# A change to a kernel

A Trainium2 kernel in raw Bass. Each change is traced through the code before it is run; then its result is given, and at the end why.

## The kernel

This version passes the check below. Parts that the changes do not touch are left out, as marked.

~~~python
import numpy as np
import concourse.bass as bass
from concourse import mybir
from concourse.alu_op_type import AluOpType as ALU
from contextlib import ExitStack
F32 = mybir.dt.float32
I32 = mybir.dt.int32
ACT = mybir.ActivationFunctionType
AX = mybir.AxisListType
DS = bass.DynSlice
B, C, CM, H, W = 2, 192, 180, 96, 96
HW = H * W
NG, TAPS, CG = 10, 9, 18
NT = HW // 128
WIN = 8
NWIN = 13
NCK = -(-NG * TAPS * CG // 128)
FAR = 3.0
# ... lines 19 to 25 stand in the diff
    def __init__(self, nc, name):
        self.nc, self.name, self.ctx, self.n = nc, name, ExitStack(), 0
        self.cell, self.turn = None, 0
    def __enter__(self):
        self.ctx.__enter__()
        return self
    def __exit__(self, *a):
        return self.ctx.__exit__(*a)
    def _name(self, kind):
        self.n += 1
        return f"{self.name}_{kind}{self.n}"
    def sb(self, shape, dt=F32):
        return self.ctx.enter_context(self.nc.sbuf_tensor(self._name("t"), shape, dt))
    def ps(self, shape):
        return self.ctx.enter_context(self.nc.psum_tensor(self._name("p"), shape, F32))
    def sem(self):
        return self.ctx.enter_context(self.nc.semaphore(self._name("s")))
    def sems(self, n):
        return [self.sem() for _ in range(n)]
    def tick(self, eng, sem):
        if self.cell is None:
            self.cell = self.sb([1, 16])
        self.turn = (self.turn + 1) % 16
        eng.memset(self.cell[:, self.turn:self.turn + 1], 0.0).then_inc(sem, 1)
    def block(self):
        return self.nc.Block()
class Shared:
    def __init__(self, tensors):
        self.d, self.n = dict(tensors), 0
    def fresh(self, name):
        self.n += 1
        return f"{name}{self.n}"
def group_norm_terms(nc, k, ST, nseg, GN):
    with Phase(nc, k.fresh("gn")) as p:
        MV = p.sb([HC, 4, 2])
        MG = p.sb([HC, 4])
        D = p.sb([HC, 4])
        Q = p.sb([HC, 4])
        V = p.sb([HC, 4])
        PM = p.ps([HC, 512])
        PV = p.ps([HC, 512])
        s_v, s_mv, s_m, s_q, s_var, s_e, s_sd = p.sems(7)
        with p.block() as blk:
            @blk.vector
            def _(e):
                for i in range(4):
                    ins = e.bn_aggr(MV[:, i, :], ST[:, i, 0:nseg, :])
                ins.then_inc(s_mv, 1)
                e.wait_ge(s_m, 1).then_inc(s_m, -1)
                e.tensor_copy(MG[:, :], PM[:, 0:4]).then_inc(s_v, 1)
                e.wait_ge(s_v, 1).then_inc(s_v, -1)
                e.tensor_tensor(D[:, :], MV[:, :, 0], MG[:, :], ALU.subtract).then_inc(s_v, 1)
                e.wait_ge(s_v, 1).then_inc(s_v, -1)
                e.tensor_tensor(D[:, :], D[:, :], D[:, :], ALU.mult).then_inc(s_v, 1)
                e.wait_ge(s_v, 1).then_inc(s_v, -1)
                e.tensor_tensor(Q[:, :], D[:, :], MV[:, :, 1], ALU.add).then_inc(s_q, 1)
                e.wait_ge(s_var, 1).then_inc(s_var, -1)
                e.tensor_scalar(V[:, :], PV[:, 0:4], EPS, None, ALU.add).then_inc(s_e, 1)
                e.wait_ge(s_sd, 1).then_inc(s_sd, -1)
                e.reciprocal(GN[:, :, 0], V[:, :]).then_inc(s_v, 1)
                e.wait_ge(s_v, 1).then_inc(s_v, -1)
                e.scalar_tensor_tensor(out=GN[:, :, 1], in0=MG[:, :], scalar=-1.0, in1=GN[:, :, 0],
                                       op0=ALU.mult, op1=ALU.mult)
            @blk.tensor
            def _(e):
                e.wait_ge(s_mv, 1).then_inc(s_mv, -1)
                e.matmul(PM[:, 0:4], k.G6[:, :], MV[:, :, 0], start=True, stop=True).then_inc(s_m, 1)
                e.wait_ge(s_q, 1).then_inc(s_q, -1)
                e.matmul(PV[:, 0:4], k.G6[:, :], Q[:, :], start=True, stop=True).then_inc(s_var, 1)
            @blk.scalar
            def _(e):
                e.wait_ge(s_e, 1).then_inc(s_e, -1)
                e.activation(V[:, :], V[:, :], ACT.Sqrt).then_inc(s_sd, 1)
# ... lines 99 to 109 left out
def first_norm_and_projections(nc, k):
# ... lines 111 to 113 left out
    with Phase(nc, "in") as p:
        X = p.sb([HC, 4, HW])
        ST = p.sb([HC, 4, 18, 6])
        GN = p.sb([HC, 4, 2])
# ... lines 118 to 135 left out
        BR = p.sb([HM, 2])
        BO = p.sb([HM, 4])
# ... lines 138 to 161 left out
        with p.block() as blk:
            @blk.sync
            def _(e):
# ... lines 165 to 170 left out
                for s in s_wr:
                    e.sem_inc(s, 1)
# ... lines 173 to 190 left out
            def _(e):
                def norm(c):
                    b, r = chunks[c]
                    for ch in range(2):
                        e.activation(XN[:, c % 2, ch, :], X[:, 2 * b + ch, r * NP:(r + 1) * NP], ACT.Identity,
                                     bias=GN[:, 2 * b + ch, 1:2], scale=GN[:, 2 * b + ch, 0:1]).then_inc(s_xn, 1)
                e.wait_ge(s_wr[0], 1).then_inc(s_wr[0], -1)
                norm(0)
                for c in range(N):
# ... lines 200 to 202 left out
                    for h in range(2):
                        e.activation(XR[:, c % 2, h, :], PB[:, h, 0:NP], ACT.Identity,
                                     bias=BR[:, h:h + 1]).then_inc(s_xr, 1)
                    e.wait_ge(s_cy, 1).then_inc(s_cy, -1)
                    for h in range(2):
                        e.activation(SY[:, c % 2, h, :], PC[:, 2 + h, 0:NP], ACT.Identity,
                                     bias=BO[:, 2 + h:3 + h]).then_inc(s_sy, 1)
# ... lines 210 to 248 left out
            def _(e):
                e.memset(Z[:, :, :], 0.0).then_inc(s_z, 1)
                for q in range(2):
                    e.sem_inc(s_st1[q], 16)
                    e.sem_inc(s_sx[q], 32)
                    e.sem_inc(s_st2[q], 16)
                e.sem_inc(s_pt, 1)
                e.wait_ge(s_wr[2], 1).then_inc(s_wr[2], -1)
                for i in range(2):
                    e.tensor_tensor(BO[:, i:i + 1], BO[:, i:i + 1], KX[:, :], ALU.add).then_inc(s_v, 1)
                e.wait_ge(s_v, 2).then_inc(s_v, -2)
                for c in range(N):
# ... lines 261 to 266 left out
                    for h in range(2):
                        ins = e.scalar_tensor_tensor(out=SX[:, q, h, :], in0=PC[:, h, 0:NP], scalar=BO[:, h:h + 1],
                                                     in1=PXR[:, :], op0=ALU.add, op1=ALU.add)
# ... lines 270 to 275 left out
                    p.tick(e, s_pt)
# ... lines 277 to 288 left out
                for i, (m, a) in enumerate(((NWIN - 1.0, 1.0), (-1.0, 1.0), (2.0, 0.0), (float(NT * NWIN), 0.0))):
                    e.tensor_scalar(FL[:, 4 + i:5 + i], FL[:, 2:3], m, a, ALU.mult, ALU.add).then_inc(s_v, 1)
# ... lines 291 to 297 left out
def sample_and_convolve(nc, k):
# ... lines 299 to 308 left out
    with Phase(nc, "dc") as p:
# ... lines 310 to 339 left out
        with p.block() as blk:
            @blk.sync
            def _(e):
# ... lines 343 to 345 left out
                for s in s_wr:
                    e.sem_inc(s, 1)
                e.sem_inc(s_free, RP)
# ... lines 349 to 381 left out
            def _(e):
                e.wait_ge(s_wr[0], 1).then_inc(s_wr[0], -1)
                def hats(m):
# ... lines 385 to 387 left out
                    e.activation(HX[:, q, u, :], HX[:, q, u, :], ACT.Abs, bias=QX[:, 0:1]).then_inc(s_ab, 1)
                    e.wait_ge(s_ab, 1).then_inc(s_ab, -1)
                    e.activation(HX[:, q, u, :], HX[:, q, u, :], ACT.Relu, bias=1.0, scale=-1.0).then_inc(s_hx, 1)
                def row_weights(i, step):
# ... lines 392 to 398 left out
                    else:
                        e.wait_ge(s_va2, 1).then_inc(s_va2, -1)
                        e.activation(HY[:, i, o, :], V[:, o, :], ACT.Relu, bias=1.0, scale=-1.0).then_inc(s_hy, 1)
# ... lines 402 to 424 left out
            def _(e):
# ... lines 426 to 445 left out
                for m in range(2, LEAD):
                    e.wait_ge(s_pt, 1).then_inc(s_pt, -1)
                    if m % 2:
                        e.sem_inc(s_free, 1)
# ... lines 450 to 482 left out
            def _(e):
                def halve(n):
                    z = Zt[:, n % 4, :].rearrange("p (t m) -> p t m", t=TAPS)
                    if n >= 2:
                        if n % 2:
                            e.wait_ge(s_sum, 1).then_inc(s_sum, -1)
                            e.sem_inc(s_va, 2)
# ... lines 490 to 492 left out
                    e.tensor_tensor(z[:, :, 0:HALF], z[:, :, 0:HALF], z[:, :, HALF:2 * HALF], ALU.add)\
# ... lines 494 to 502 left out
            def _(e):
                e.sem_inc(s_st[0], 16)
                e.sem_inc(s_hyf, 2)
                e.sem_inc(s_ff, 1)
# ... lines 507 to 509 left out
                def rows(i, s):
# ... lines 511 to 513 left out
                    e.tensor_tensor(V[:, o, :], OYT[:, i % 2, o].unsqueeze(2).to_broadcast([128, CM // 4, WIN]),
                                    TAB[:, i, 0:WIN].unsqueeze(1).to_broadcast([128, CM // 4, WIN]), ALU.add)\
                        .then_inc(s_rw, 1)
                def add_up(b, i, conv):
                    e.wait_ge(s_f, 1).then_inc(s_f, -1)
                    total = k.SUM[:, b, conv, :]
                    e.tensor_tensor(total, total, PF[:, conv * CM:(conv + 1) * CM], ALU.add)
                    a = ACC[:, i, conv, :]
                    e.scalar_tensor_tensor(out=a, in0=a, scalar=TAB[:, i, WIN:WIN + 1],
                                           in1=PF[:, conv * CM:(conv + 1) * CM], op0=ALU.mult, op1=ALU.add).then_inc(s_ff, 1)
# ... lines 524 to 536 left out
                def weigh(n):
# ... lines 538 to 542 left out
                    e.tensor_tensor(
# ... lines 544 to 546 left out
                        ALU.mult).then_inc(s_z, 1)
                    if j == NB - 1:
                        p.tick(e, s_hyf)
                def quarter(n):
                    e.wait_ge(s_half, 2).then_inc(s_half, -2)
                    z = Zt[:, n % 4:n % 4 + 2, :].rearrange("p s (t m) -> p (s t) m", t=TAPS)
                    e.tensor_tensor(ZQ[:, n // 2 % 2, :, :], z[:, :, 0:2 * CG], z[:, :, 2 * CG:4 * CG], ALU.add)\
                        .then_inc(s_qt, 2)
                def sum_rows(n):
# ... lines 556 to 558 left out
                    e.tensor_tensor(VA[:, n // NG % 2, g * LEN:(g + 2) * LEN].rearrange("p (t i) -> p t i", i=CG),
                                    z[:, :, 0:CG], z[:, :, CG:2 * CG], ALU.add).then_inc(s_sum, 1)
# ... lines 561 to 576 left out
                p.tick(e, s_pt)
                weigh(1)
                p.tick(e, s_pt)
                weigh(2)
                p.tick(e, s_pt)
                quarter(0)
                weigh(3)
                p.tick(e, s_pt)
                sum_rows(0)
                weigh(4)
                p.tick(e, s_pt)
# ... lines 588 to 596 left out
def mix_and_expand(nc, k):
# ... lines 598 to 602 left out
    with Phase(nc, "mx") as p:
# ... lines 604 to 623 left out
        (s_w, s_o1, s_mean, s_v, s_fa, s_l, s_lx, s_ex, s_at, s_ab, s_bb, s_g0, s_g1, s_pe, s_xo, s_bn) = p.sems(16)
# ... lines 625 to 627 left out
        with p.block() as blk:
# ... lines 629 to 647 left out
            def _(e):
# ... lines 649 to 656 left out
                for c in range(N):
# ... lines 658 to 661 left out
                    for h in range(2):
                        ins = e.activation(G0[:, q, h, :].rearrange("p (y x) -> p y x", x=128), FB[:, c % RF, :, h, :],
                                           ACT.Identity, bias=BB[:, b, h:h + 1], scale=AT[:, b, 1:2])
# ... lines 665 to 699 left out
            def _(e):
# ... lines 701 to 708 left out
                chained(e.scalar_tensor_tensor(out=MN[:, :, :], in0=PL[:, 0:8].rearrange("p (b i) -> p b i", b=B),
                                               scalar=1.0 / HW, in1=BD[:, :].unsqueeze(1).to_broadcast([HM, B, 4]),
                                               op0=ALU.mult, op1=ALU.add))
                e.tensor_tensor(FA[:, :, :], MN[:, :, 0:2], MN[:, :, 2:4], ALU.add).then_inc(s_fa, 1)
                e.wait_ge(s_l, 1)
                chained(e.tensor_tensor(L[:, :, :], PL[0:1, 8:12].rearrange("p (b i) -> p b i", b=B),
                                        BA[:, :].unsqueeze(1).to_broadcast([1, B, 2]), ALU.add))
                chained(e.tensor_reduce(LM[:, :], L[:, :, :], AX.X, ALU.max))
                e.tensor_tensor(L[:, :, :], L[:, :, :], LM[:, :].unsqueeze(2).to_broadcast([1, B, 2]), ALU.subtract)\
                    .then_inc(s_lx, 1)
                e.wait_ge(s_ex, 1)
                chained(e.tensor_reduce(LM[:, :], L[:, :, :], AX.X, ALU.add))
                chained(e.reciprocal(LM[:, :], LM[:, :]))
                e.tensor_tensor(L[:, :, :], L[:, :, :], LM[:, :].unsqueeze(2).to_broadcast([1, B, 2]), ALU.mult)\
# ... lines 723 to 725 left out
                for b in range(B):
                    chained(e.tensor_scalar(BB[:, b, :], BD[:, 0:2], AT[:, b, 1:2], None, ALU.mult))
                    chained(e.scalar_tensor_tensor(out=BB[:, b, :], in0=BD[:, 2:4], scalar=AT[:, b, 0:1],
                                                   in1=BB[:, b, :], op0=ALU.mult, op1=ALU.add))
                p.tick(e, s_bb)
                def mix(c):
# ... lines 732 to 735 left out
                    for h in range(2):
                        ins = e.scalar_tensor_tensor(out=G1[:, q, h, :].rearrange("p (y x) -> p y x", x=128),
                                                     in0=FB[:, c % RF, :, 2 + h, :], scalar=AT[:, b, 0:1],
                                                     in1=G0[:, q, h, :].rearrange("p (y x) -> p y x", x=128),
                                                     op0=ALU.mult, op1=ALU.add)
                    ins.then_inc(s_g1, 1)
                def expand(c):
# ... lines 743 to 747 left out
                    for m in range(2):
                        e.scalar_tensor_tensor(out=XO[:, q, m, :], in0=PE[c % 3][:, m, 0:NP], scalar=BE[:, m:m + 1],
                                               in1=XI[:, c % RF, m, :], op0=ALU.add, op1=ALU.add).then_inc(s_xo, 1)
# ... lines 751 to 775 left out
def edges_and_merge(nc, k):
# ... lines 777 to 780 left out
    with Phase(nc, "ed") as p:
        GN = p.sb([HC, 4, 2])
# ... lines 783 to 792 left out
        s_w, s_v, s_z, s_xn, s_t, s_e, s_pe, s_xo, s_bf, s_tf, s_x1f = p.sems(11)
# ... lines 794 to 803 left out
        with p.block() as blk:
            @blk.sync
            def _(e):
# ... lines 807 to 809 left out
                for s in s_wr:
                    e.sem_inc(s, 1)
# ... lines 812 to 827 left out
            def _(e):
                e.wait_ge(s_z, 1).then_inc(s_z, -1)
                for b in range(B):
                    if b:
                        e.wait_ge(s_bf, 1).then_inc(s_bf, -1)
                    for i in range(4):
                        e.wait_ge(s_x1[i], 16).then_inc(s_x1[i], -16)
                        for h in range(2):
                            e.activation(XPv[:, h, 1 + i * QR:1 + (i + 1) * QR, 1:1 + W],
                                         X1[:, h, i * QR * W:(i + 1) * QR * W].rearrange("p (y x) -> p y x", x=W),
                                         ACT.Identity, bias=GN[:, 2 * b + h, 1:2],
                                         scale=GN[:, 2 * b + h, 0:1]).then_inc(s_xn, 1)
            @blk.gpsimd
            def _(e):
                e.memset(XP[:, :, :], 0.0).then_inc(s_z, 1)
                for c, (b, r) in enumerate(chunks):
# ... lines 844 to 850 left out
                    for h in range(2):
                        e.tensor_tensor(tile(T1, q, h), at(r, -1, 0, h), at(r, 1, 0, h), ALU.add)
                        ins = e.tensor_tensor(tile(T2, q, h), at(r, 0, -1, h), at(r, 0, 1, h), ALU.add)
# ... lines 854 to 866 left out
            def _(e):
                e.wait_ge(s_wr[1], 1).then_inc(s_wr[1], -1)
                def merge(c):
# ... lines 870 to 874 left out
                    for m in range(2):
                        e.scalar_tensor_tensor(out=XO[:, q, m, :], in0=PE[q][:, m, 0:NP], scalar=BM[:, m:m + 1],
                                               in1=X1[:, m, r * NP:(r + 1) * NP],
                                               op0=ALU.add, op1=ALU.add).then_inc(s_v, 1)
# ... lines 879 to 882 left out
                for c, (b, r) in enumerate(chunks):
                    q = c % 2
                    e.wait_ge(s_t, 1).then_inc(s_t, -1)
                    for h in range(2):
                        e.tensor_tensor(T1[:, q, h, :], T1[:, q, h, :], T2[:, q, h, :], ALU.add).then_inc(s_v, 1)
                    e.wait_ge(s_v, 2).then_inc(s_v, -2)
                    for h in range(2):
                        ins = e.scalar_tensor_tensor(out=tile(E, q, h), in0=at(r, 0, 0, h), scalar=5.0,
                                                     in1=tile(T1, q, h), op0=ALU.mult, op1=ALU.subtract)
                    ins.then_inc(s_e, 1)
                    if c + 2 < len(chunks):
                        p.tick(e, s_tf)
                    if r == NCH - 1 and b + 1 < B:
                        p.tick(e, s_bf)
                    if r >= 1:
                        merge(c - 1)
                    if r == NCH - 1:
                        merge(c)
                        if b + 1 < B:
                            p.tick(e, s_x1f)
def wkv(nc, k):
    T = 512
# ... lines 905 to 908 left out
    RKV, RX, RE, REV = 3, 2, 3, 4
    yf_v = k.d["yfd"].rearrange("b h p n -> b (h p) n")
    yb_v = k.d["ybd"].rearrange("b h p n -> b (h p) n")
    with Phase(nc, "wk") as p:
        GN = p.sb([HC, 4, 2])
# ... lines 914 to 921 left out
        EE = p.sb([128, RE, 3, T])
# ... lines 923 to 929 left out
        PP = [p.ps([128, 2, T]) for _ in range(2)]
        PA = p.ps([128, 3, T])
        PW = p.ps([128, T])
        (s_w, s_z, s_ew, s_cst, s_xn, s_mm, s_kv, s_o, s_d0, s_act, s_b2, s_e, s_a2, s_co, s_cp, s_b2v, s_ev, s_pq,
# ... lines 934 to 941 left out
        with p.block() as blk:
# ... lines 943 to 997 left out
            def _(e):
# ... lines 999 to 1006 left out
                def norm(n):
# ... lines 1008 to 1011 left out
                    for d in range(2):
                        for h in range(2):
                            x = XI[:, q, 2 * d + h, ::-1] if d else XI[:, q, 2 * d + h, :]
                            ins = e.activation(XN[:, q, 2 * d + h, :], x, ACT.Identity,
                                               bias=GN[:, 2 * b + h, 1:2], scale=GN[:, 2 * b + h, 0:1])
                    ins.then_inc(s_xn, 1)
                def unload(n, i):
# ... lines 1019 to 1023 left out
                    e.activation(KV[:, q, 2 * i:2 * i + 2, :], PP[(3 * n + i) % 2][:, :, :], ACT.Copy).then_inc(s_kv, 1)
# ... lines 1025 to 1028 left out
                for n in range(N + 1):
                    q, b = n % 2, n % 2
                    if n < N:
# ... lines 1032 to 1035 left out
                        for j in range(3):
                            e.activation(B2[:, q, j, :], D0[:, j, :], ACT.Relu, bias=WD[:, j:j + 1], scale=-1.0)\
                                .then_inc(*own())
                        e.wait_ge(s_act, seen[0])
                        e.activation(B2[:, q, :, :], B2[:, q, :, :], ACT.Exp, scale=-1.0).then_inc(s_b2, 1)
# ... lines 1041 to 1046 left out
                        for j in range(3):
                            e.activation(EE[:, n % RE, j, :], D0[:, j, :], ACT.Relu, bias=U[:, j:j + 1], scale=-1.0)\
                                .then_inc(*own())
                        e.wait_ge(s_act, seen[0])
                        e.activation(EE[:, n % RE, :, :], EE[:, n % RE, :, :], ACT.Exp, bias=CT[:, 0:1], scale=-1.0)\
# ... lines 1052 to 1054 left out
                        for j in range(3):
                            e.activation(D0[:, j, :], D0[:, j, :], ACT.Relu, bias=EW[:, j:j + 1]).then_inc(*own())
# ... lines 1057 to 1060 left out
                    if n >= 1:
                        m = n - 1
                        e.wait_ge(s_t3, m + 1)
                        e.activation(EE[:, m % RE, :, :], EE[:, m % RE, :, :], ACT.Ln).then_inc(*own())
                        e.wait_ge(s_act, seen[0])
                        e.activation(EE[:, m % RE, :, :], EE[:, m % RE, :, :], ACT.Exp, scale=-1.0).then_inc(s_r, 1)
# ... lines 1067 to 1072 left out
            def _(e):
                e.wait_ge(s_w, 16 * 14)
                for n in range(NF):
                    q = n % RX
                    e.wait_ge(s_xn, n + 1)
                    for t in range(6):
# ... lines 1079 to 1082 left out
                        dst = PP[g % 2][:, t % 2, :]
# ... lines 1084 to 1094 left out
            def _(e):
# ... lines 1096 to 1098 left out
                for n in range(N + 1):
                    if n >= 1:
# ... lines 1101 to 1106 left out
                        e.tensor_tensor(EV[:, m % REV, :, :], EE[:, m % RE, :, :], values(m), ALU.mult).then_inc(s_ev, 1)
                    if n < N:
# ... lines 1109 to 1112 left out
                        e.wait_ge(s_b2, n + 1)
                        if n >= 2:
                            e.wait_ge(s_pq, 6 * (n - 1))
                        e.tensor_tensor(B2V[:, n % 2, :, :], B2[:, n % 2, :, :], values(n), ALU.mult).then_inc(s_b2v, 1)
            @blk.vector
            def _(e):
# ... lines 1119 to 1122 left out
                e.tensor_scalar(WD[:, :], EW[:, :], -1.0, None, ALU.mult).then_inc(s_cst, 1)
                e.tensor_scalar(PW[:, 0:3], EW[:, :], -1.0, None, ALU.mult).then_inc(s_cst, 1)
                e.tensor_scalar(U[:, :], U[:, :], -1.0, TOP, ALU.mult, ALU.add).then_inc(s_cst, 1)
                e.wait_ge(s_cst, 6)
                def maxima(n):
# ... lines 1128 to 1134 left out
                    for j in range(3):
                        key = KV[:, q, j, ::-1] if n >= NF else KV[:, q, j, :]
                        e.tensor_tensor_scan(S[:, b, 0, j, 1:T + 1], PW[:, j:j + 1].to_broadcast([128, T]), key,
                                             S[:, b, 0, j, 0:1], ALU.add, ALU.max).then_inc(s_o, 1)
# ... lines 1139 to 1142 left out
                    e.tensor_tensor(D0[:, :, :], keys, S[:, b, 0, :, 0:T], ALU.subtract).then_inc(s_d0, 1)
                def sums(n):
# ... lines 1145 to 1149 left out
                    for i, src in ((2, B2), (1, B2V)):
                        for j in range(3):
                            e.tensor_tensor_scan(S[:, b, i, j, 1:T + 1], PA[:, j, :], src[:, q, j, :],
                                                 S[:, b, i, j, 0:1], ALU.mult, ALU.add).then_inc(s_pq, 1)
                    e.wait_ge(s_ev, n + 1)
                    e.wait_ge(s_pq, 6 * n + 6)
                    e.tensor_tensor(EE[:, n % RE, :, :], EE[:, n % RE, :, :], S[:, b, 2, :, 0:T], ALU.add)\
                        .then_inc(s_t3, 1)
                    e.tensor_tensor(EV[:, n % REV, :, :], EV[:, n % REV, :, :], S[:, b, 1, :, 0:T], ALU.add)\
                        .then_inc(s_t1, 1)
                def divide(n):
                    e.wait_ge(s_r, n + 1)
                    e.wait_ge(s_t1, n + 1)
                    e.tensor_tensor(EV[:, n % REV, :, :], EV[:, n % REV, :, :], EE[:, n % RE, :, :], ALU.mult)\
# ... lines 1164 to 1171 left out
        with p.block() as blk:
            @blk.sync
            def _(e):
                for s, total in ((s_w, 16 * 14), (s_z, 1), (s_ew, 1), (s_cst, 6), (s_xn, NF), (s_mm, 3 * NF), (s_kv, 3 * NF),
                                 (s_o, 3 * N), (s_d0, N), (s_b2, N), (s_e, N), (s_a2, N), (s_co, N), (s_cp, N),
# ... lines 1177 to 1185 left out
def gate_and_project(nc, k):
    T = 512
# ... lines 1188 to 1190 left out
    with Phase(nc, "gp") as p:
        GN = p.sb([HC, 4, 2])
# ... lines 1193 to 1205 left out
        GB = p.sb([HC, 2, 2])
# ... lines 1207 to 1212 left out
        (s_w, s_xn, s_r, s_sg, s_s, s_h, s_m, s_d, s_sq, s_var, s_ln, s_rs, s_hn, s_af, s_po, s_xo, s_bn, s_ep) = p.sems(18)
# ... lines 1214 to 1216 left out
        with p.block() as blk:
# ... lines 1218 to 1246 left out
            def _(e):
                def norm(n):
# ... lines 1249 to 1252 left out
                    for h in range(2):
                        ins = e.activation(XN[:, n % R2, h, :], XI[:, n % RX, h, :], ACT.Identity,
                                           bias=GN[:, 2 * b + h, 1:2], scale=GN[:, 2 * b + h, 0:1])
# ... lines 1256 to 1266 left out
                def spread(n):
# ... lines 1268 to 1270 left out
                    e.activation(RS[:, n % 3, :], PV[n % 2][:, :], ACT.Ln, bias=EP[:, 0:1]).then_inc(s_ln, 1)
                    e.wait_ge(s_ln, n + 1)
                    e.activation(RS[:, n % 3, :], RS[:, n % 3, :], ACT.Exp, scale=-0.5).then_inc(s_rs, 1)
                def affine(n):
                    e.wait_ge(s_hn, n + 1)
                    for h in range(2):
                        ins = e.activation(HN[:, n % 3, h, :], HN[:, n % 3, h, :], ACT.Identity,
                                           bias=GB[:, h, 1:2], scale=GB[:, h, 0:1])
# ... lines 1279 to 1332 left out
            def _(e):
                for n in range(N):
                    e.wait_ge(s_yy[n % RY], 32 * (n // RY + 1))
                    e.tensor_tensor(YF[:, n % RY, :, :], YF[:, n % RY, :, :], YB[:, n % RY, :, ::-1], ALU.add)\
                        .then_inc(s_s, 1)
            @blk.vector
            def _(e):
                e.memset(EP[:, :], EPS).then_inc(s_ep, 1)
                def put(n):
                    q = n % R2
                    e.wait_ge(s_po, n + 1)
                    if n >= R2:
                        e.wait_ge(s_st[q], 16 * (n // R2))
                    e.tensor_tensor(XO[:, q, :, :], PO[:, :, :], XI[:, n % RX, :, :], ALU.add).then_inc(s_xo, 1)
                def statistics(n):
                    e.wait_ge(s_xo, n + 1)
                    for m in range(2):
                        ins = e.bn_stats(k.ST2[:, 2 * (n // NCH) + m, n % NCH, :], XO[:, n % R2, m, :])
                    ins.then_inc(s_bn, 1)
                def scale(n):
                    e.wait_ge(s_rs, n + 1)
                    if n >= 3:
                        e.wait_ge(s_po, n - 2)
                    e.tensor_tensor(HN[:, n % 3, :, :], HH[:, n % 5, :, :],
                                    RS[:, n % 3, :].unsqueeze(1).to_broadcast([HC, 2, T]), ALU.mult).then_inc(s_hn, 1)
                def gate(n):
                    e.wait_ge(s_s, n + 1)
                    e.wait_ge(s_sg, n + 1)
                    e.scalar_tensor_tensor(out=HH[:, n % 5, :, :], in0=YF[:, n % RY, :, :], scalar=0.5,
                                           in1=SG[:, n % R2, :, :], op0=ALU.mult, op1=ALU.mult).then_inc(s_h, 1)
                def centre(n):
                    e.wait_ge(s_m, n + 1)
                    e.tensor_tensor(HH[:, n % 5, :, :], HH[:, n % 5, :, :],
                                    PM[n % 2][:, :].unsqueeze(1).to_broadcast([HC, 2, T]), ALU.subtract).then_inc(s_d, 1)
                for i in range(N + 4):
                    if 3 <= i < N + 3:
                        scale(i - 3)
                    if i < N:
                        gate(i)
                    if 4 <= i:
                        put(i - 4)
                    if 1 <= i <= N:
                        centre(i - 1)
                    if 4 <= i:
                        statistics(i - 4)
        with p.block() as blk:
            @blk.sync
            def _(e):
                for s, total in ((s_w, 64), (s_xn, N), (s_r, N), (s_sg, N), (s_s, N), (s_h, N), (s_m, N), (s_d, N),
                                 (s_sq, N), (s_var, N), (s_ln, N), (s_rs, N), (s_hn, N), (s_af, N), (s_po, N), (s_xo, N),
                                 (s_bn, N), (s_ep, 1)):
                    e.wait_ge(s, total).then_inc(s, -total)
                for q in range(RX):
                    e.wait_ge(s_xi[q], 16 * (N // RX)).then_inc(s_xi[q], -16 * (N // RX))
                for q in range(RY):
                    e.wait_ge(s_yy[q], 32 * (N // RY)).then_inc(s_yy[q], -32 * (N // RY))
                for q in range(R2):
                    e.wait_ge(s_st[q], 16 * (N // R2)).then_inc(s_st[q], -16 * (N // R2))
DI = 2 * C
ND = DI // 128
RK = 12
NS = 16
def mamba_inputs(nc, k):
    T = 512
    NCH = HW // T
    with Phase(nc, "mi") as p:
        GN = p.sb([HC, 4, 2])
        group_norm_terms(nc, k, k.ST2, 18, GN)
        XI = p.sb([HC, 3, 2, T])
        XN = p.sb([HC, 3, 2, T])
        XH = p.sb([128, 2, ND, T + 3])
        CV = p.sb([128, 2, ND, T])
        XV = p.sb([128, 2, ND, T])
        SZ = p.sb([128, 2, ND, T])
# ... lines 1407 to 1413 stand in the diff
        WI = p.sb([HC, 2, 2 * DI])
        WX = p.sb([128, ND, RK + 2 * NS])
        WT = p.sb([RK, DI])
        CW = p.sb([128, ND, 4])
        CB = p.sb([128, ND])
        BT = p.sb([128, ND])
        PX = p.ps([128, ND, T])
        PZ = p.ps([128, ND, T])
        PD = p.ps([RK + 2 * NS, T])
        (s_w, s_v, s_va, s_lt, s_xn, s_px, s_pz, s_xh, s_cv, s_xv, s_zf, s_pd, s_xd, s_sx, s_dt, s_df, s_ex,
         s_ln, s_clip, s_so, s_fe, s_b2) = p.sems(22)
        s_wr = p.sems(3)
        s_xi = p.sems(3)
        s_sxv, s_ssz, s_sxd, s_sdl = (p.sems(2) for _ in range(4))
        N = B * NCH
        def flat(t, q):
            return t[:, q, :, :].rearrange("p d t -> p (d t)")
        def cols(dram, n):
            b, t0 = n // NCH, n % NCH * T
            return dram[b, :, t0:t0 + T].rearrange("(d p) t -> p d t", p=128)
        with p.block() as blk:
            @blk.sync
            def _(e):
                for dst, src in ((WI[:, :, :], k.d["w_inT"].rearrange("(h p) o -> p h o", p=HC)),
                                 (WX[:, :, :], k.d["w_xT"].rearrange("(d p) o -> p d o", p=128)),
                                 (WT[:, :], k.d["w_dtT"]), (CW[:, :, :], k.d["conv_wT"]),
                                 (CB[:, :], k.d["conv_bT"]), (BT[:, :], k.d["b_dtT"])):
                    e.dma_start(dst, src).then_inc(s_w, 16)
                e.wait_ge(s_w, 96).then_inc(s_w, -96)
                for s in s_wr:
                    e.sem_inc(s, 1)
                def load(n):
                    b, t0 = n // NCH, n % NCH * T
                    e.dma_start(XI[:, n % 3, :, :], k.d["x3"][b, :, :, t0:t0 + T].rearrange("h p n -> p h n"))\
                        .then_inc(s_xi[n % 3], 16)
                for n in range(3):
                    load(n)
                for n in range(N + 3):
                    q = n % 2
                    if n >= 3:
                        e.wait_ge(s_so, 1).then_inc(s_so, -1)
                        e.dma_start(cols(k.d["dld"], n - 3), DL[:, (n - 3) % 2, :, :]).then_inc(s_sdl[(n - 3) % 2], 16)
                    if n < N:
                        e.wait_ge(s_sx, 1).then_inc(s_sx, -1)
                        b, t0 = n // NCH, n % NCH * T
                        e.dma_start(cols(k.d["xvd"], n), XV[:, q, :, :]).then_inc(s_sxv[q], 16)
                        e.dma_start(k.d["bcd"][b, :, t0:t0 + T], XD[RK:, q, :]).then_inc(s_sxd[q], 16)
                    m = n - 1 if n < N else n - 2
                    if 0 <= m and n != N and n <= N + 1:
                        e.dma_start(cols(k.d["szd"], m), SZ[:, m % 2, :, :]).then_inc(s_ssz[m % 2], 16)
                    if n + 3 < N:
                        load(n + 3)
            @blk.scalar
            def _(e):
                e.wait_ge(s_wr[0], 1).then_inc(s_wr[0], -1)
                for q in range(2):
                    e.sem_inc(s_ssz[q], 16)
                    e.sem_inc(s_sxv[q], 16)
                    e.sem_inc(s_sdl[q], 16)
                def norm(n):
                    b = n // NCH
                    e.wait_ge(s_xi[n % 3], 16).then_inc(s_xi[n % 3], -16)
                    for h in range(2):
                        ins = e.activation(XN[:, n % 3, h, :], XI[:, n % 3, h, :], ACT.Identity,
                                           bias=GN[:, 2 * b + h, 1:2], scale=GN[:, 2 * b + h, 0:1])
                    ins.then_inc(s_xn, 1)
                def fill(n):
                    e.wait_ge(s_px, 1).then_inc(s_px, -1)
                    e.activation(XH[:, n % 2, :, 3:T + 3], PX[:, :, :], ACT.Copy).then_inc(s_xh, 1)
                norm(0)
                fill(0)
# ... lines 1485 to 1491 stand in the diff
                        e.wait_ge(s_pz, 1).then_inc(s_pz, -1)
                        e.wait_ge(s_ssz[r], 16).then_inc(s_ssz[r], -16)
                        e.activation(SZ[:, r, :, :], PZ[:, :, :], ACT.Silu).then_inc(s_zf, 1)
                    if n < N:
                        e.wait_ge(s_cv, 1).then_inc(s_cv, -1)
                        e.wait_ge(s_sxv[q], 16).then_inc(s_sxv[q], -16)
                        e.activation(XV[:, q, :, :], CV[:, q, :, :], ACT.Silu).then_inc(s_xv, 1)
                    if n + 1 < N:
                        fill(n + 1)
                    if n >= 1:
                        e.preload_act_table_set("natural_log_exp_and_others")
                    if 1 <= n <= N:
                        e.wait_ge(s_dt, 1).then_inc(s_dt, -1)
                        e.wait_ge(s_fe, 1).then_inc(s_fe, -1)
                        for d in range(ND):
                            e.activation(XS[:, (n - 1) % 3, d, :], PZ[:, d, :], ACT.Relu, bias=BT[:, d:d + 1])
                        for d in range(ND):
                            ins = e.activation(EE[:, r, d, :], PZ[:, d, :], ACT.Abs, bias=BT[:, d:d + 1])
                        ins.then_inc(s_va, 1)
                        e.wait_ge(s_va, 1).then_inc(s_va, -1)
                        e.sem_inc(s_df, 1)
                        e.activation(EE[:, r, :, :], EE[:, r, :, :], ACT.Exp, scale=-1.0).then_inc(s_va, 1)
                        e.wait_ge(s_va, 1).then_inc(s_va, -1)
                        e.sem_inc(s_ex, 1)
# ... lines 1516 to 1522 stand in the diff
                    e.wait_ge(s_ssz[q], 16).then_inc(s_ssz[q], -16)
                    e.wait_ge(s_sxv[q], 16).then_inc(s_sxv[q], -16)
                    e.wait_ge(s_sdl[q], 16).then_inc(s_sdl[q], -16)
            @blk.tensor
            def _(e):
                e.wait_ge(s_wr[1], 1).then_inc(s_wr[1], -1)
                def inner(n, P_, first, sem):
                    for d in range(ND):
                        for h in range(2):
                            o = first + d * 128
                            ins = e.matmul(P_[:, d, :], WI[:, h, o:o + 128], XN[:, n % 3, h, :],
                                           start=(h == 0), stop=(h == 1))
                    ins.then_inc(sem, 1)
                e.wait_ge(s_xn, 1).then_inc(s_xn, -1)
                inner(0, PX, 0, s_px)
                for n in range(N + 1):
                    if n + 1 < N:
                        e.wait_ge(s_xn, 1).then_inc(s_xn, -1)
                        inner(n + 1, PX, 0, s_px)
                    if n >= 1:
                        e.wait_ge(s_xd, 1).then_inc(s_xd, -1)
                        e.wait_ge(s_zf, 1).then_inc(s_zf, -1)
                        for d in range(ND):
                            ins = e.matmul(PZ[:, d, :], WT[:, d * 128:(d + 1) * 128], XD[0:RK, (n - 1) % 2, :],
                                           start=True, stop=True)
                        ins.then_inc(s_dt, 1)
                    if n < N:
                        e.wait_ge(s_xv, 1).then_inc(s_xv, -1)
                        for d in range(ND):
                            ins = e.matmul(PD[:, :], WX[:, d, :], XV[:, n % 2, d, :], start=(d == 0),
                                           stop=(d == ND - 1))
                        ins.then_inc(s_pd, 1)
                    if n >= 1:
                        e.wait_ge(s_df, 1).then_inc(s_df, -1)
                    if n < N:
                        inner(n, PZ, DI, s_pz)
# ... lines 1559 to 1565 stand in the diff
                for q in range(2):
                    e.sem_inc(s_sxd[q], 16)
                e.sem_inc(s_fe, 3)
                def conv(n):
                    q = n % 2
                    if n % NCH == 0 and n:
                        e.memset(XH[:, q, :, 0:3], 0.0).then_inc(s_v, 1)
                    else:
                        e.tensor_copy(XH[:, q, :, 0:3], XH[:, 1 - q, :, T:T + 3]).then_inc(s_v, 1)
                    e.wait_ge(s_xh, 1).then_inc(s_xh, -1)
                    e.wait_ge(s_v, 1).then_inc(s_v, -1)
                    for d in range(ND):
                        e.tensor_scalar(CV[:, q, d, :], XH[:, q, d, 3:3 + T], CW[:, d, 3:4], CB[:, d:d + 1],
                                        ALU.mult, ALU.add).then_inc(s_v, 1)
                    for j in range(3):
                        e.wait_ge(s_v, 3).then_inc(s_v, -3)
                        for d in range(ND):
                            ins = e.scalar_tensor_tensor(out=CV[:, q, d, :], in0=XH[:, q, d, j:j + T],
                                                         scalar=CW[:, d, j:j + 1], in1=CV[:, q, d, :],
                                                         op0=ALU.mult, op1=ALU.add)
                            if j < 2:
                                ins.then_inc(s_v, 1)
                    ins.then_inc(s_cv, 1)
# ... lines 1589 to 1612 stand in the diff
                    q = n % 2
                    if n >= 3:
                        whole(n - 3)
                    if n + 1 < N:
                        conv(n + 1)
                    if n < N:
                        e.wait_ge(s_sxd[q], 16).then_inc(s_sxd[q], -16)
                        e.wait_ge(s_pd, 1).then_inc(s_pd, -1)
                        e.tensor_copy(XD[:, q, :], PD[:, :]).then_inc(s_xd, 1)
                        p.tick(e, s_sx)
                    if 1 <= n <= N:
                        small(n - 1)
                e.wait_ge(s_fe, 3).then_inc(s_fe, -3)
                for q in range(2):
                    e.wait_ge(s_sxd[q], 16).then_inc(s_sxd[q], -16)
def mamba_scan(nc, k):
    T = 512
    TB = T // 128
    NCH = HW // T
    NC = B * NCH
    N = NC * NS
    RB, RA, RT, RH, RG = 6, 3, 3, 3, 3
    WT = DI + NS
    with Phase(nc, "ms") as p:
        XV = p.sb([128, 2, ND, T])
        DL = p.sb([128, 2, ND, T])
        SZ = p.sb([128, 2, ND, T])
        DU = p.sb([128, ND, T])
        BR = p.sb([NS, 2, T])
        UT = p.sb([128, 2, TB, WT])
        XI = p.sb([HC, 2, 2, T])
        CB = p.sb([128, RB, T])
        BU = p.sb([128, RT, TB, DI])
        DA = p.sb([128, RA, ND, T])
        HH = p.sb([128, RH, ND, T])
        G = p.sb([128, RG, ND, T])
        YY = p.sb([128, ND, T])
        XO = p.sb([HC, 2, 2, T])
        CAR = p.sb([128, NS, ND])
        ZC = p.sb([128, ND])
        AL = p.sb([128, ND, NS])
        DD = p.sb([128, ND])
        WO = p.sb([128, ND, C])
        PB = p.ps([128, ND, T])
        PY = p.ps([128, ND, T])
        PO = p.ps([128, 2, T])
        (s_w, s_al, s_an, s_c0, s_scan, s_car, s_da, s_ba, s_db, s_g, s_acc, s_du, s_pt, s_ev, s_fy, s_yz,
         s_po, s_xo) = p.sems(18)
        s_wr = p.sems(3)
        s_cb = p.sems(RB)
        s_in = p.sems(2)
        s_ix = p.sems(2)
        s_st = p.sems(2)
        with p.block() as blk:
            @blk.sync
            def _(e):
                for dst, src in ((AL[:, :, :], k.d["a_log"].rearrange("(d p) n -> p d n", p=128)), (DD[:, :], k.d["d_T"]),
                                 (WO[:, :, :], k.d["w_outT"].rearrange("(d p) o -> p d o", p=128))):
                    e.dma_start(dst, src).then_inc(s_w, 16)
                e.wait_ge(s_w, 48).then_inc(s_w, -48)
                for s in s_wr:
                    e.sem_inc(s, 1)
                def load(c):
                    b, t0, q = c // NCH, c % NCH * T, c % 2
                    for dst, src in ((DL, k.d["dld"]), (XV, k.d["xvd"]), (SZ, k.d["szd"])):
                        e.dma_start(dst[:, q, :, :], src[b, :, t0:t0 + T].rearrange("(d p) t -> p d t", p=128))\
                            .then_inc(s_in[q], 16)
                    e.dma_start(BR[:, q, :], k.d["bcd"][b, 0:NS, t0:t0 + T]).then_inc(s_in[q], 16)
                def load_x(c):
                    b, t0, q = c // NCH, c % NCH * T, c % 2
                    e.dma_start(XI[:, q, :, :], k.d["x3"][b, :, :, t0:t0 + T].rearrange("h p n -> p h n"))\
                        .then_inc(s_ix[q], 16)
                def spread(i):
                    c, n = i // NS, i % NS
                    b, t0 = c // NCH, c % NCH * T
                    if i >= RB:
                        e.wait_ge(s_g, i - RB + 1)
                    src = k.d["bcd"][b, NS + n, t0:t0 + T]
                    e.dma_start(CB[:, i % RB, :], src.unsqueeze(0).to_broadcast([128, T])).then_inc(s_cb[i % RB], 16)
                for c in range(2):
                    load(c)
                    load_x(c)
                for i in range(N + NS):
                    if i < N:
                        spread(i)
                    c, n = i // NS - 1, i % NS
                    if n == 8 and 0 <= c and c + 2 < NC:
                        e.wait_ge(s_yz, ND * (c + 1))
# ... lines 1701 to 1711 left out
            def _(e):
# ... lines 1713 to 1726 left out
                for i in range(N):
# ... lines 1728 to 1745 left out
                    for d in range(ND):
                        ins = e.activation(DA[:, i % RA, d, :], DL[:, c % 2, d, :], ACT.Exp, scale=AL[:, d, n:n + 1])
                    ins.then_inc(s_da, 1)
            @blk.gpsimd
            def _(e):
                def gain(c):
# ... lines 1752 to 1755 left out
                    e.tensor_tensor(DU[:, :, :], DL[:, q, :, :], XV[:, q, :, :], ALU.mult).then_inc(s_du, 1)
                gain(0)
                for i in range(N):
# ... lines 1759 to 1765 left out
                    e.tensor_tensor(G[:, i % RG, :, :], HH[:, i % RH, :, :],
                                    CB[:, i % RB, :].unsqueeze(1).to_broadcast([128, ND, T]),
                                    ALU.mult).then_inc(s_g, 1)
# ... lines 1769 to 1825 left out
            def _(e):
# ... lines 1827 to 1831 left out
                e.tensor_scalar(AL[:, :, :], AL[:, :, :], -1.0, None, ALU.mult).then_inc(s_an, 1)
                def scan(i, d):
# ... lines 1834 to 1841 left out
                    e.tensor_tensor_scan(HH[:, i % RH, d, :], DA[:, i % RA, d, :], PB[:, d, :],
                                         CAR[:, n, d:d + 1], ALU.mult, ALU.add).then_inc(s_scan, 1)
                def skip_path(c, d):
                    e.wait_ge(s_acc, ND * (NS * c + NS - 1) + d + 1)
                    e.scalar_tensor_tensor(out=PY[:, d, :], in0=XV[:, c % 2, d, :], scalar=DD[:, d:d + 1],
                                           in1=PY[:, d, :], op0=ALU.mult, op1=ALU.add).then_inc(s_fy, 1)
                def gate(c, d):
                    e.wait_ge(s_fy, ND * c + d + 1)
                    e.tensor_tensor(YY[:, d, :], PY[:, d, :], SZ[:, c % 2, d, :], ALU.mult).then_inc(s_yz, 1)
                def put(c):
# ... lines 1852 to 1856 left out
                    e.tensor_tensor(XO[:, q, :, :], PO[0:HC, :, :], XI[:, q, :, :], ALU.add).then_inc(s_xo, 1)
# ... lines 1858 to 1969 left out
~~~

## The check

Each version is built for the chip and then run in the instruction-level simulator with its race detector on. The run must end, and the outputs must be finite and agree with the reference within bounds. A version can fail by a data race, a semaphore race, a deadlock, NaN or inf, wrong values, a read of memory that it has not written, or a refusal by the build. The simulator fills memory that was never written with NaN and refuses most reads of bytes that still belong to an earlier tile.

## Change 1, to the kernel above

~~~diff
--- before.py
+++ after.py
@@ -19,7 +19,6 @@
 PADT = 4
 ROWS = 208
 EPS = 1e-5
-NEAR1 = 2.0 ** -7
 HC = C // 2
 HM = CM // 2
 class Phase:
@@ -1407,7 +1406,7 @@
         XD = p.sb([RK + 2 * NS, 2, T])
         XS = p.sb([128, 3, ND, T])
         EE = p.sb([128, 2, ND, T])
-        ES = p.sb([128, ND, T])
+        EU = p.sb([128, 2, ND, T])
         DL = p.sb([128, 2, ND, T])
         PP = p.sb([128, 2, ND, T])
         LT = p.sb([128, 1])
@@ -1485,7 +1484,7 @@
                 norm(1)
                 e.wait_ge(s_b2, 1).then_inc(s_b2, -1)
                 e.preload_act_table_set("natural_log_exp_and_others")
-                e.activation(LT[:, :], LT[:, :], ACT.Ln, bias=1.0).then_inc(s_lt, 1)
+                e.activation(LT[:, :], LT[:, :], ACT.Ln).then_inc(s_lt, 1)
                 for n in range(N + 2):
                     q, r = n % 2, (n - 1) % 2
                     if 1 <= n <= N:
@@ -1516,7 +1515,7 @@
                     if n >= 2:
                         e.wait_ge(s_clip, 1).then_inc(s_clip, -1)
                         e.wait_ge(s_sdl[q], 16).then_inc(s_sdl[q], -16)
-                        e.activation(DL[:, q, :, :], EE[:, q, :, :], ACT.Ln, bias=1.0).then_inc(s_ln, 1)
+                        e.activation(DL[:, q, :, :], EU[:, q, :, :], ACT.Ln).then_inc(s_ln, 1)
                     if n + 2 < N:
                         norm(n + 2)
                 for q in range(2):
@@ -1559,7 +1558,7 @@
             @blk.vector
             def _(e):
                 e.wait_ge(s_wr[2], 1).then_inc(s_wr[2], -1)
-                e.memset(LT[:, :], NEAR1)
+                e.memset(LT[:, :], 1.0)
                 e.tensor_tensor(BT[:, :], BT[:, :], BT[:, :], ALU.add).then_inc(s_b2, 1)
                 e.memset(XH[:, 1, :, T:T + 3], 0.0).then_inc(s_v, 1)
                 e.wait_ge(s_v, 1).then_inc(s_v, -1)
@@ -1589,24 +1588,17 @@
                 def small(n):
                     q = n % 2
                     e.wait_ge(s_ex, 1).then_inc(s_ex, -1)
-                    e.tensor_scalar(ES[:, :, :], EE[:, q, :, :], NEAR1, None, ALU.min).then_inc(s_v, 1)
+                    e.tensor_scalar(EU[:, q, :, :], EE[:, q, :, :], 1.0, None, ALU.add).then_inc(s_v, 1)
                     e.wait_ge(s_v, 1).then_inc(s_v, -1)
-                    e.tensor_scalar(EE[:, q, :, :], EE[:, q, :, :], NEAR1, None, ALU.max).then_inc(s_clip, 1)
-                    e.scalar_tensor_tensor(out=PP[:, q, :, :], in0=ES[:, :, :], scalar=-1.5, in1=ES[:, :, :],
-                                           op0=ALU.add, op1=ALU.mult).then_inc(s_v, 1)
-                    e.wait_ge(s_v, 1).then_inc(s_v, -1)
-                    e.scalar_tensor_tensor(out=PP[:, q, :, :], in0=PP[:, q, :, :], scalar=3.0, in1=ES[:, :, :],
-                                           op0=ALU.add, op1=ALU.mult).then_inc(s_v, 1)
-                    e.wait_ge(s_v, 1).then_inc(s_v, -1)
+                    e.scalar_tensor_tensor(out=PP[:, q, :, :], in0=EU[:, q, :, :], scalar=1.0, in1=EE[:, q, :, :],
+                                           op0=ALU.subtract, op1=ALU.subtract).then_inc(s_clip, 2)
+                    e.wait_ge(s_clip, 1).then_inc(s_clip, -1)
+                    e.tensor_tensor(PP[:, q, :, :], XS[:, n % 3, :, :], PP[:, q, :, :], ALU.subtract).then_inc(s_fe, 1)
                 def whole(n):
                     q = n % 2
                     e.wait_ge(s_ln, 1).then_inc(s_ln, -1)
                     e.scalar_tensor_tensor(out=DL[:, q, :, :], in0=DL[:, q, :, :], scalar=LT[:, 0:1],
-                                           in1=XS[:, n % 3, :, :], op0=ALU.subtract, op1=ALU.add).then_inc(s_v, 1)
-                    e.wait_ge(s_v, 1).then_inc(s_v, -1)
-                    p.tick(e, s_fe)
-                    e.scalar_tensor_tensor(out=DL[:, q, :, :], in0=PP[:, q, :, :], scalar=1.0 / 3.0,
-                                           in1=DL[:, q, :, :], op0=ALU.mult, op1=ALU.add).then_inc(s_so, 1)
+                                           in1=PP[:, q, :, :], op0=ALU.subtract, op1=ALU.add).then_inc(s_so, 1)
                 e.wait_ge(s_lt, 1).then_inc(s_lt, -1)
                 conv(0)
                 for n in range(N + 3):
~~~

### Trace

**Step 1. The hunks.**
- Constants: `NEAR1` is removed.
- Buffers of `mamba_inputs`: `ES` [128, ND, T] goes and `EU` [128, 2, ND, T] comes.
- Scalar prologue: the `Ln` on `LT` loses `bias=1.0`.
- Scalar loop: the `Ln` into `DL` reads `EU[:, q]` instead of `EE[:, q]` and has no bias.
- Vector prologue: `LT` is set to 1.0.
- `small`: writes `EU`, then `PP` with `s_clip` +2. A Vector wait on `s_clip` is added. A `tensor_tensor` reads `XS` and `PP` and adds 1 to `s_fe`.
- `whole`: one instruction instead of two. It reads `PP` instead of `XS`. The `s_v` wait and `p.tick(e, s_fe)` go.

**Step 2. Names and space.** Is `NEAR1` or `ES` still used? The printed code shows no other use, and the hunks replace every use in this phase. ND is 384/128 = 3, so a two-slot buffer takes 2*3*512*4 = 12288 bytes per partition. Nine buffers of 12288 bytes (XI, XN, CV, XV, SZ, EE, EU, DL, PP) make 110592. XH 12360, XD 4096, XS 18432, WI 6144, WX 528 and WT 1536 bring that to 153688. The usable size is about 208 KiB, so there is ample room.

**Step 3. Arithmetic.** With u = exp(-|x|), EU = fl(1+u). `(EU - 1) - EE` is the rounding excess, and PP = XS - excess. Then DL = ln(EU) - LT + PP, where LT = ln(1) cancels a table offset. That is relu(x) + log1p(u) with a first-order correction. The missing division by EU matters only at about 1e-7. The values agree, and Ln sees inputs in [1, 2].

**Step 4. Operands.** All new operands lie in SBUF as fp32 at partition 0, shape [128, 3, 512]. `LT[:, 0:1]` is a [P, 1] scalar. The Vector engine allows these forms.

**Step 5. `EU` hand-over.** The add writes `EU[q]` and `e.wait_ge(s_v, 1)` covers it before the next instruction reads it. The scalar reads `EU[q]` after `s_clip`. Slot reuse: `small(n+2)` runs on Vector trip n+3, after `whole(n)` has passed `e.wait_ge(s_ln, 1)`, so the Ln of n has read the slot. That orders the reuse.

**Step 6. `s_fe` and `XS`.** It starts at 3. The scalar's wait for index m needs m+1 units, so `small(m-3)` has completed. `small` is now the last reader of `XS[m%3]`, so the three slots are protected. At the end there are N = 36 increments, 36 scalar waits and 3 left, which the closing `e.wait_ge(s_fe, 3)` takes.

**Step 7. `EE` reuse.** The scalar writes `EE` index m at its trip m+1. At the end of its trip m it waits on `s_clip` for index m-2, and the last read of that slot is the instruction that raises `s_clip`. This holds if the scalar really meets that increment. So who else takes from `s_clip`?

**Step 8. Two consumers on `s_clip`.** The increment is `.then_inc(s_clip, 2)`. The Vector queue does `e.wait_ge(s_clip, 1).then_inc(s_clip, -1)`, and the scalar queue does the same under `if n >= 2`. By hand:
- Vector trip 1, `small(0)`: +2 gives 2. The Vector takes one, leaving 1 for the scalar.
- Scalar trip 1: raises `s_ex` for index 0 and has no `s_clip` wait, since n < 2.
- Scalar trip 2: Relu, Abs and Exp, then `e.sem_inc(s_ex, 1)` for index 1. Only after that comes its `s_clip` wait for index 0.
- Vector trip 2, `small(1)`: passes `s_ex`, issues the add, waits on `s_v`, issues the `PP` instruction and reaches its own `s_clip` wait.

Does anything order the scalar's take of index 0 before the Vector's wait of index 1? The `s_ex` increment is before that take, not after it. `s_ln` for index 0 is waited on only in `whole(0)`, on Vector trip 3. `s_v` belongs to the Vector alone. No line orders the two.

**Step 9. What the missing order permits.** If the scalar's take is late, `s_clip` still holds 1 when the Vector reaches the wait of `small(1)`. The wait is met by the increment of `small(0)` while the `PP` instruction of `small(1)` is in flight. The following `tensor_tensor` then reads `PP[:, 1]` unguarded. The Trainium skill's page on VectorE perf modes says the DRAIN does not make a same-engine read after write safe. In likely timing the scalar takes its unit promptly while two 1536-element Vector instructions run, so the values would probably be right. The protocol remains unsafe, because different increments can meet this wait and a decrement on another engine is unordered with it.

**Step 10. Can the scalar steal the Vector's unit?** Its next wait comes after `s_dt`. The PE raises that after `s_xd`, which the Vector issues on a trip after the previous `small`, and so after its `s_clip` wait. That direction is ordered. A middle trip, `small(17)`, repeats step 8: the scalar's take for index 16 floats against the Vector's wait for 17. The same holds up to `small(35)`.

**Step 11. Was this in the passing code?** There `s_clip` had one producer and one consumer. The producer could run ahead, but each unit could go to only one wait. Where three queues need the loaded weights of this phase, the kernel uses three semaphores (`s_wr = p.sems(3)`). The shared consumer is new.

**Step 12. `PP` into `whole`.** The `tensor_tensor` raises only `s_fe`, which the Vector does not wait on until the end. For middle indices, later `s_v` waits of `conv` and `small` stand in between. For index 35 (`small` on trip 36, `whole` on trip 38) only `whole(34)` intervenes, and `s_ln` for 35 derives from the earlier `s_clip` instruction. No semaphore covers that last `PP` write, which is a weaker and much later concern.

**Step 13. Deadlock.** Per index `s_clip` gets 2 and loses 2, ending at zero. `s_so`, `s_ln` and `s_v` balance too. No cycle appears.

**Step 14. Weighing.** Arithmetic, space and counts hold. The first fault is at `small(1)`: two queues decrement `s_clip` with nothing ordering the scalar's take of the previous index before the Vector's wait. That missing order exists on every schedule, and a race detector should name it as a semaphore race. The possible data race on `PP` follows from it, and the tail case of step 12 comes later. The forecast is a semaphore race on `s_clip`.

Verdict before the run: it fails with a semaphore race (chance of passing: 7 in 100).

### Result

The version failed with a semaphore race.

~~~text
SemaphoreRace: DVE (I-107083) waits for semaphore $199 mi_s42 >= 1 but is not ordered after Activation (I-105195) (decremented it to 0), which can make it false again: on hardware the wait may pass before that, after it, or never.
~~~

## Trying a fix

Step 8 found this: `mi_s42` is `s_clip`, and DVE's wait for 1 in `small` is unordered with Activation's take to 0. The Vector queue needs its own semaphore, `s_v`, leaving `s_clip` one consumer. Step 12's uncovered `PP` write receives an `s_v` wait too.

~~~diff
--- before.py
+++ after.py
@@ -1592,7 +1592,10 @@
                     e.wait_ge(s_v, 1).then_inc(s_v, -1)
                     e.scalar_tensor_tensor(out=PP[:, q, :, :], in0=EU[:, q, :, :], scalar=1.0, in1=EE[:, q, :, :],
-                                           op0=ALU.subtract, op1=ALU.subtract).then_inc(s_clip, 2)
-                    e.wait_ge(s_clip, 1).then_inc(s_clip, -1)
-                    e.tensor_tensor(PP[:, q, :, :], XS[:, n % 3, :, :], PP[:, q, :, :], ALU.subtract).then_inc(s_fe, 1)
+                                           op0=ALU.subtract, op1=ALU.subtract).then_inc(s_v, 1)
+                    e.wait_ge(s_v, 1).then_inc(s_v, -1)
+                    e.sem_inc(s_clip, 1)
+                    e.tensor_tensor(PP[:, q, :, :], XS[:, n % 3, :, :], PP[:, q, :, :], ALU.subtract).then_inc(s_v, 1)
+                    e.wait_ge(s_v, 1).then_inc(s_v, -1)
+                    e.sem_inc(s_fe, 1)
                 def whole(n):
                     q = n % 2
~~~

Only the scalar queue now decrements `s_clip`: 36 increments meet 36 waits. Each `s_v` unit is taken before the next is raised, and both `sem_inc` lines follow the completion they report. `s_fe` keeps its three spare units, and `PP` is complete before `whole`, the last index included. No space is added. The remaining risk is a value or ordering fault in the change that the race hid, which looks small. Chance of passing: 90 in 100.

The patched version passed the check.

The pass confirms the pair of `s_clip` and `s_v` lines only together with the `s_v` wait after the last subtract, which no run tested alone; the version was not run on a chip. The patch cures the fault. "Each `s_v` unit is taken before the next is raised" holds in `small`, but `conv` raises three before `e.wait_ge(s_v, 3)`. It gives up letting Vector issue `whole` while that subtract runs.

## Why change 1 failed

The message names the missing order: Vector's wait is not ordered after a decrement that can make it false again. Nothing orders it before that decrement either. Before the change only the scalar took `s_clip`, and Vector guarded its chain with `s_v`. On a chip an early wait would leave the in-place subtract unguarded. The Trainium skill's VectorE page measured its stale tail for a copy of the tail just written, not for a full-length read like this one.

The trace in hindsight. Step 8 decided it. Step 10 is false at the end of the loop. Scalar trip 37 (n = N + 1) has no `s_dt` wait, so after taking the unit of index 34 on trip 36 the scalar can reach its `s_clip` wait for index 35 before Vector has taken its own unit of `small(34)`, and take that unit too. The scalar then stops at `s_sdl[1]`, which needs the store after `whole(33)`, while Vector, still inside `small(34)`, has not reached `whole(33)`. That is a hang, which step 13's balanced counts do not exclude. Step 2's total of 153688 bytes recounts correctly, but leaves out the small buffers and the shared tensors whose shapes are not printed. Step 9's timing estimate remains a guess, since the result shows the missing order and no wrong value. Step 12's concern, no semaphore on the last `PP` write, was not reported, so the runs leave it open. The patched version does not have it, because an `s_v` wait now follows that write.

To carry over. When a change adds a wait with a decrement to a semaphore that another engine also waits on and decrements, look for a chain that orders each decrement of the other engine that can make such a wait false before or after that wait, and then ask which increments the wait counts. Balanced totals, such as +2 against two takes of 1, do not supply it.
